# A change to a kernel

A Trainium2 kernel in raw Bass. Each change is traced through the code before it is run; then its result is given, and at the end why.

## The inputs

From the reference program:

~~~python
kernel_name = 'mk_recurrent_d1_jaxref_r8_47ee75'
~~~

The reference program's inputs, by name, type and shape:

~~~text
L0_attn_x: float32 [4, 512, 256]
L0_attn_log_decay: float32 [16]
L0_attn_Wq: float32 [256, 256]
L0_attn_Wk: float32 [256, 256]
L0_attn_Wv: float32 [256, 256]
L0_attn_Wo: float32 [256, 256]
L0_attn_Wg1: float32 [256, 16]
L0_attn_Wg2: float32 [16, 256]
L0_attn_norm_w: float32 [256]
L0_ffn_input2: float32 [256, 256]
L0_ffn_scale: float32 []
L0_ffn_scale1: float32 []
~~~

## The kernel

This version passes the check below. Parts that the changes do not touch are left out, as marked.

~~~python
from contextlib import ExitStack
import concourse.bass as bass
from concourse import mybir
F32 = mybir.dt.float32
F32R = mybir.dt.float32r
BF16 = mybir.dt.bfloat16
I32 = mybir.dt.int32
ALU = mybir.AluOpType
ACT = mybir.ActivationFunctionType
AX_X = mybir.AxisListType.X
P = 128
EPS = 1e-5
def layer_kernel(nc, x, log_decay, Wq, Wk, Wv, Wo, Wg1, Wg2, norm_w, W2, scale, scale1, out):
    B, N, D = x.shape
    H = log_decay.shape[0]
    E = D // H
    NB = N // P
    KH = D // P
    HH = H // KH
    C = P // 2
    GR = Wg1.shape[1]
    S = 2
    T = S * P
# ... lines 24 to 30 stand in the diff
    E4_OVER = (2.0 ** 127) / 232.0
    with ExitStack() as ctx:
        def sb(name, shape, dt=F32):
            return ctx.enter_context(nc.sbuf_tensor(name, shape, dt))
        def sem(name):
            return ctx.enter_context(nc.semaphore(name))
        x_sb = sb("x_sb", [P, B * NB, D])
# ... lines 38 to 55 left out
        scales = sb("scales", [P, 2])
        inv_scales = sb("inv_scales", [P, 2])
        descale = sb("descale", [P, 1])
        ld_row = sb("ld_row", [P, H])
        ld_col = sb("ld_col", [P, KH])
# ... lines 61 to 66 stand in the diff
        lag_decay = sb("lag_decay", [P, H, C])
        decay_mask = sb("decay_mask", [P, 4, 4 * C])
# ... lines 69 to 72 left out
        k_logdecay = sb("k_logdecay", [P, H])
        k_decay = sb("k_decay", [P, H])
        chunk_decay = sb("chunk_decay", [P, KH])
        own_head = sb("own_head", [P, HH])
# ... lines 77 to 83 stand in the diff
        table_load = sb("table_load", [P, 2])
        bn6 = sb("bn6", [P, S, 6])
# ... lines 86 to 88 left out
        rstd = sb("rstd", [P, 2, S])
        shift = sb("shift", [P, 2, S])
# ... lines 91 to 102 stand in the diff
        qd = sb("qd", [P, 2, KH, T])
        k_nat = sb("k_nat", [P, S, D])
        kd = sb("kd", [P, 2, S, D])
        kT = sb("kT", [P, 2, KH, T])
        v_par = sb("v_par", [P, 2, 2 * (W + E)])
# ... lines 108 to 110 left out
        probs = sb("probs", [P, 4, S, 4 * C])
        state_mid = sb("state_mid", [P, PAIRS, KH, S, 2 * E])
        state_end = sb("state_end", [P, PAIRS, KH, S, 2 * E])
        own_mid = sb("own_mid", [P, 2, KH, S, 2 * E])
# ... lines 115 to 126 stand in the diff
        b_s = ctx.enter_context(nc.psum_tensor("b_s", [P, 1024], F32))
        b_o = ctx.enter_context(nc.psum_tensor("b_o", [P, 1024], F32))
        b_x = ctx.enter_context(nc.psum_tensor("b_x", [P, 512], F32))
# ... lines 130 to 142 stand in the diff
        ps_last = [b_q[:, 0:D], b_k[:, 0:D]]
        ps_k = b_k[:].rearrange("p (s n) -> p s n", s=S)
# ... lines 145 to 147 left out
        ps_spread = b_v[:, 0:KH * P].rearrange("p (k t) -> p k t", k=KH)
        s_x = [sem(f"x_loaded_{n}") for n in range(4)]
# ... lines 150 to 154 left out
        s_ld = sem("log_decay_loaded")
        s_small = sem("small_loaded")
        s_pool = sem("pool_constants")
# ... lines 158 to 163 stand in the diff
        s_g1w = sem("wg1_stack_ready")
# ... lines 165 to 172 left out
        s_shift = sem("rstd_shift_ready")
        s_xn = sem("xn_ready")
        s_xTps = sem("xT_in_psum")
        s_xThi = sem("xT_hi_ready")
        s_y4 = sem("e4_y_ready")
        s_xTlo = sem("xT_lo_ready")
        s_exp = sem("e4_exp_ready")
        s_e4 = sem("e4_magic_ready")
        s_e4sum = sem("e4_sum_ready")
        s_e4q = sem("e4_q_ready")
        s_over = sem("e4_over_ready")
        s_xqT = sem("xqT_ready")
        s_qps = sem("q_in_psum")
        s_q = sem("q_silu_ready")
        s_qpar = sem("q_par_ready")
# ... lines 188 to 190 left out
        s_kd = sem("kd_ready")
        s_kTps = sem("kT_in_psum")
        s_kT = sem("kT_ready")
# ... lines 194 to 197 left out
        s_v = sem("v_ready")
        s_gateps = sem("gate_in_psum")
        s_gate = sem("gate_tanh_ready")
        s_ffnps = sem("ffn_in_psum")
        s_ffn = sem("ffn_silu_ready")
        s_score = sem("scores_in_psum")
        s_probs = sem("probs_ready")
        s_u = sem("state_steps_in_psum")
# ... lines 206 to 210 left out
        s_og = sem("og_ready")
        s_sq = sem("og_sq_ready")
        s_sum = sem("head_sums_in_psum")
        s_rs = sem("og_rs_steps")
        s_spread = sem("rs_spread_ready")
        s_rsps = sem("rs_in_psum")
        s_on = sem("on_ready")
# ... lines 218 to 224 left out
        def need(eng, s, v):
            if v > 0:
                eng.wait_ge(s, v)
        def known(n):
            return 0 <= n < STEPS
        def pair(n):
            return n % PAIRS
        def pos(n):
            return n // PAIRS
        def x_tiles(n):
            first = S * NB * pair(n) + pos(n)
            return slice(first, first + NB + 1, NB)
# ... lines 237 to 240 left out
        x_v = x.rearrange("b (c p) d -> p (b c) d", p=P)
# ... lines 242 to 244 left out
        def _(sp):
            def load_w(n, w):
                sp.dma_start(w_f32[:, n], w.rearrange("(k p) n -> p k n", p=P)).then_inc(s_w[n], 16)
            sp.dma_start(x_sb[:, x_tiles(0), :], x_v[:, x_tiles(0), :]).then_inc(s_x[0], 16)
# ... lines 249 to 260 stand in the diff
                    sp.dma_start(x_sb[:, b * NB + 1:b * NB + NB, :], x_v[:, b * NB + 1:b * NB + NB, :]).then_inc(s_x[2 + p], 16)
            sp.dma_start(wo_f32[:], Wo.rearrange("(k p) n -> p k n", p=P)).then_inc(s_wo, 16)
            for kk in range(KH):
                sp.dma_start(nw_col[:, kk:kk + 1], norm_w[kk * P:kk * P + P].unsqueeze(1)).then_inc(s_wo, 16)
# ... lines 265 to 267 left out
            last = x_tiles(STEPS - 1)
# ... lines 269 to 275 left out
        def _(pool):
            g = nc.gpsimd
            def norm_factors(n):
                u = n % 2
                pool.wait_ge(s_mv, n + 1)
                g.tensor_tensor(var_eps[:], mean_var[:, u, :, 1], eps_col[:], ALU.add).then_inc(s_ve, 1)
                g.tensor_tensor(neg_mean[:], mean_var[:, u, :, 0], minus_one[:], ALU.mult).then_inc(s_ve, 1)
                pool.wait_ge(s_ve, 3 * n + 1)
                need(pool, s_xn, n - 1)
                g.tensor_tensor(rstd[:, u], var_eps[:], minus_half[:], ALU.pow).then_inc(s_ve, 1)
                pool.wait_ge(s_ve, 3 * n + 3)
# ... lines 287 to 293 stand in the diff
            def decay_q(n):
                pool.wait_ge(s_q, n + 1)
                need(pool, s_ops, n - 1)
                g.tensor_tensor(qd[:, n % 2].rearrange("p k (s t) -> p k s t", s=S), q_silu[:].rearrange("p k (s t) -> p k s t", s=S),
                                q_decay[:].unsqueeze(2).broadcast_to([P, KH, S, P]), ALU.mult).then_inc(s_qd, 1)
# ... lines 299 to 306 left out
            def own_state_mid(n):
                pool.wait_ge(s_mid, mids(n))
                need(pool, s_ops, n - 1)
                keep_own(own_mid[:, n % 2], state_mid[:, pair(n)]).then_inc(s_ownmid, 1)
            def own_state_end(n):
                if pos(n) == NB - 1:
                    return
# ... lines 314 to 324 stand in the diff
                g.tensor_tensor(y[:, n % 2], sg[:].rearrange("p (s d) -> p s d", s=S), x_sb[:, x_tiles(n), :], ALU.add).then_inc(s_y, 1)
            g.iota(pos_row[:], pattern=[[0, 2], [1, C]], base=1, channel_multiplier=0, allow_small_or_imprecise_dtypes=True).then_inc(s_pool, 1)
            g.iota(lag[:], pattern=[[1, C]], base=0, channel_multiplier=-1, allow_small_or_imprecise_dtypes=True).then_inc(s_pool, 1)
# ... lines 328 to 334 stand in the diff
            g.affine_select(out=ident[:], in_=ident[:], compare_op=ALU.not_equal, fill=1.0, base=0,
                            pattern=[[-1, P]], channel_multiplier=1).then_inc(s_pool, 1)
            g.memset(ones_row[:], 1.0).then_inc(s_pool, 1)
            pool.wait_ge(s_pool, 7)
# ... lines 339 to 347 left out
            g.affine_select(out=own_head[:], in_=own_head[:], compare_op=ALU.is_ge, fill=0.0, base=E - 1,
                            pattern=[[E, HH]], channel_multiplier=-1).then_inc(s_pool, 1)
            norm_factors(0)
            g.memset(wg1_a[:].bitcast(F32), 0.0).then_inc(s_pool, 1)
            g.memset(wg1_b[:].bitcast(F32), 0.0).then_inc(s_pool, 1)
# ... lines 353 to 358 stand in the diff
                pool.wait_ge(s_pool, 16 + c)
# ... lines 360 to 366 stand in the diff
            pool.wait_ge(s_w2q, 3)
            g.tensor_tensor(w2_m[:], w2_y[:], w2_f32[:], ALU.add).then_inc(s_w2sum, 1)
            round_y(0)
# ... lines 370 to 385 stand in the diff
                    decay_k(n + 1)
                if known(n + 3):
                    norm_factors(n + 3)
        @block.scalar
        def _(act):
            a = nc.scalar
            def normalise(n):
                u = n % 2
                act.wait_ge(s_shift, n + 1)
                need(act, s_xTps, n - 1)
                tiles = x_tiles(n)
                a.activation(xn[:, u, 0], x_sb[:, tiles.start, :], ACT.Identity, bias=shift[:, u, 0:1], scale=rstd[:, u, 0:1])
                a.activation(xn[:, u, 1], x_sb[:, tiles.start + NB, :], ACT.Identity, bias=shift[:, u, 1:2],
                             scale=rstd[:, u, 1:2]).then_inc(s_xn, 1)
            def high_xT(n):
                act.wait_ge(s_xTps, n + 1)
# ... lines 402 to 421 stand in the diff
                need(act, s_kd, n)
# ... lines 423 to 429 left out
            def high_g1(n):
                act.wait_ge(s_g1ps, n + 1)
                need(act, s_gateps, n)
                a.activation(g1T[:], ps_g1T, ACT.Copy).then_inc(s_g1hi, 1)
            def gate(n):
                act.wait_ge(s_gateps, n + 1)
                need(act, s_og, n - 1)
                dst = gate_tanh[:, n % 2].rearrange("p c (z t) -> p z c t", z=KH * S)
                src = ps_gate.rearrange("p k (s c t) -> p (k s) c t", s=S, c=2)
                a.activation(dst, src, ACT.Tanh, scale=0.5).then_inc(s_gate, 1)
            def silu_ffn(n):
                act.wait_ge(s_ffnps, n + 1)
                need(act, s_sg, n - 2)
# ... lines 443 to 449 stand in the diff
                need(act, s_sum, n)
                a.activation(og_sq[:], og[:], ACT.Square).then_inc(s_sq, 1)
# ... lines 452 to 492 stand in the diff
                if known(n + 2) and n > 0:
# ... lines 494 to 514 stand in the diff
                    find_over(1)
                    act.wait_ge(s_dvec, 7)
                    silu_ffn(0)
                if known(n + 2):
# ... lines 519 to 529 left out
        def _(dve):
            v = nc.vector
            def stats(n):
                dve.wait_ge(s_x[n] if n < PAIRS else s_x[2 + pair(n)], 16 if n < PAIRS else 32)
                tiles = x_tiles(n)
                for s in range(S):
                    v.bn_stats(bn6[:, s], x_sb[:, tiles.start + NB * s, :]).then_inc(s_bn, 1)
                need(dve, s_shift, n - 1)
                for s in range(S):
                    dve.wait_ge(s_bn, S * n + s + 1)
                    mv = v.bn_aggr(mean_var[:, n % 2, s], bn6[:, s])
# ... lines 541 to 552 stand in the diff
                v.tensor_scalar(e4_magic[:], e4_exp[:], E4_MIN, E4_MAGIC, ALU.max, ALU.mult).then_inc(s_e4, 1)
# ... lines 554 to 568 stand in the diff
                dve.wait_ge(s_u, n + 1)
                need(dve, s_ownmid, n - PAIRS + 1)
                if pos(n) == 0:
                    v.tensor_copy(state_mid[:, p], ps_u[:, 0]).then_inc(s_mid, 1)
# ... lines 573 to 578 left out
            def add_state_end(n):
                if pos(n) == NB - 1:
                    return
                p = pair(n)
                dve.wait_ge(s_mid, mids(n))
                need(dve, s_ownend, n - PAIRS + 1)
                for half in range(KH):
                    st = v.scalar_tensor_tensor(out=state_end[:, p, half], in0=state_mid[:, p, half], scalar=chunk_decay[:, half:half + 1],
                                                in1=ps_u[:, 1, half], op0=ALU.mult, op1=ALU.add)
                st.then_inc(s_end, 1)
            def gate_o(n):
                dve.wait_ge(s_ops, n + 1)
                dve.wait_ge(s_gate, n + 1)
                need(dve, s_sq, n)
# ... lines 593 to 630 stand in the diff
                dve.wait_ge(s_ffn, n + 1)
                dve.wait_ge(s_y, n)
                cols = slice(s * D, s * D + D)
                v.tensor_tensor(sg[:, cols], ps_last[s], ffn_silu[:, n % 3, cols], ALU.mult).then_inc(s_lastsg, 1)
# ... lines 635 to 639 left out
            def product(n):
                dve.wait_ge(s_outps, S * (n + 1))
                dve.wait_ge(s_ffn, n + 1)
                need(dve, s_y, n)
                v.tensor_tensor(sg[:], b_q[:], ffn_silu[:, n % 3], ALU.mult).then_inc(s_sg, 1)
# ... lines 645 to 664 stand in the diff
            v.tensor_tensor(own_block[:], own_head[:].rearrange("p (a b) -> p a b", b=2)[:, :, 0],
                            own_head[:].rearrange("p (a b) -> p a b", b=2)[:, :, 1], ALU.add)
# ... lines 667 to 675 stand in the diff
            dve.wait_ge(s_wg1, 16)
            dve.wait_ge(s_pool, 14)
            g1_cols = slice(0, 96)
# ... lines 679 to 688 left out
            v.tensor_scalar(w2_y[:], w2_f32[:], scales[:, 1:2], None, ALU.mult).then_inc(s_w2q, 1)
            dve.wait_ge(s_w2q, 1)
# ... lines 691 to 698 stand in the diff
            v.tensor_copy(wg2_hi[low_rows], wg2_f32[low_rows]).then_inc(s_g2w, 1)
            for r in (0, 1, 3):
                rows = slice(32 * r, 32 * r + GR)
# ... lines 702 to 738 stand in the diff
                    dve.wait_ge(s_w2q, 5)
                    v.scalar_tensor_tensor(out=w2_fp8[:], in0=w2_over[:], scalar=0.0, in1=w2_q[:], op0=ALU.mult, op1=ALU.add).then_inc(s_w2q, 1)
                if nxt:
                    put_nan(n + 1)
                if known(n + 3):
                    stats(n + 3)
                if known(n + 2):
                    low_xT(n + 2)
                if cur:
# ... lines 748 to 758 stand in the diff
                add_x_last(s)
        @block.tensor
        def _(pe):
# ... lines 762 to 771 stand in the diff
                mm.then_inc(s_xTps, 1)
            def project_q(n):
                u = n % 2
                pe.wait_ge(s_xThi, n + 1)
                need(pe, s_sg, n - 2)
                for part in (w_hi, w_lo):
                    for half in range(KH):
                        for kk in range(KH):
                            t.matmul(ps_q[:, half], part[:, 0, kk, half * P:half * P + P], xT_hi[:, u, kk],
                                     start=(part is w_hi and half == 0 and kk == 0), stop=False, skip_group_check=True)
                pe.wait_ge(s_xTlo, n + 1)
                for half in range(KH):
                    for kk in range(KH):
                        mm = t.matmul(ps_q[:, half], w_hi[:, 0, kk, half * P:half * P + P], xT_lo[:, u, kk],
                                      start=False, stop=(kk == KH - 1), skip_group_check=True)
                mm.then_inc(s_qps, 1)
            def project_nat(n, s, dst, w):
                u = n % 2
                tok = slice(s * P, s * P + P)
# ... lines 791 to 802 left out
            def project_v(n, s):
                if s == 0 and n > 0:
                    pe.wait_ge(s_g1lo, n + 1)
                mm = project_nat(n, s, ps_v, 2)
                if s == S - 1:
                    mm.then_inc(s_vps, 1)
            def project_g1(n):
                u = n % 2
                pe.wait_ge(s_v, max(n, 1))
                if n == 2:
                    pe.wait_ge(s_dvec, 8)
                for kk in range(KH):
                    t.matmul(ps_g1T, wg1_a[:, kk], xT_hi[:, u, kk], start=(kk == 0), stop=False)
                for kk in range(KH):
                    mm = t.matmul(ps_g1T, wg1_b[:, kk], xT_lo[:, u, kk], start=False, stop=(kk == KH - 1))
                mm.then_inc(s_g1ps, 1)
            def gate(n):
                pe.wait_ge(s_g1lo, n + 1)
                pe.wait_ge(s_probs, 4 * max(n, 1))
                need(pe, s_gate, n)
                for half in range(KH):
# ... lines 824 to 830 stand in the diff
                    for kk in range(KH):
                        mm = t.matmul(ps_ffn[:, s], xqT[:, n % 2, kk, s * P:s * P + P], w2_fp8[:, kk],
                                      start=(s == 0 and kk == 0), stop=(kk == KH - 1), skip_group_check=True)
                mm.then_inc(s_ffnps, 1)
            def transpose_k(n):
                pe.wait_ge(s_k, n + 1)
                for s in range(S):
# ... lines 838 to 881 stand in the diff
                    return
# ... lines 883 to 899 left out
            def from_chunk(n, half, s):
# ... lines 901 to 904 left out
                for par in range(2):
                    for r in range(4):
                        for c in range(2):
                            rows = slice(c * C, c * C + C)
# ... lines 909 to 911 left out
                            mm = t.matmul(ps_o[32 * r:32 * r + 32, c, z:z + C], v_par[rows, u, blk:blk + 2 * E],
                                          probs[rows, r, s, i:i + C],
                                          start=(c == 0 and pos(n) == 0 and half == 0 and s == 0 and par == 0),
                                          stop=(par == 1), skip_group_check=True)
                if half == KH - 1 and s == S - 1:
# ... lines 917 to 922 stand in the diff
                            j = 2 * s + c
                            z = (half * S + s) * C
                            mm = t.matmul(ps_sum[32 * j:32 * j + 32], head_sum[:, half, 0:32], og_sq[:, c, z:z + C],
                                          start=(half == 0), stop=(half == KH - 1), skip_group_check=True)
# ... lines 927 to 934 stand in the diff
                mm.then_inc(s_rsps, 1)
            def project_o(n):
                pe.wait_ge(s_on, n + 1)
                if known(n + 2):
                    pe.wait_ge(s_qpar, 2 * (n + 3))
                for s in range(S):
                    dst = ps_out[:, s] if n < STEPS - 1 else ps_last[s]
                    for kk in range(KH):
                        mm = t.matmul(dst, on[:, kk, s * P:s * P + P], wo_scaled[:, kk], start=(kk == 0 and (s == 0 or n == STEPS - 1)),
                                      stop=(kk == KH - 1), skip_group_check=True)
                    mm.then_inc(s_outps, 1)
            def keep_warm(count):
                for _ in range(count):
                    t.matmul(ps_score[1][:, 0:P], ident[:], ident[:], start=True, stop=True)
# ... lines 949 to 956 left out
            project_k(0, 1)
# ... lines 958 to 1001 stand in the diff
                if cur:
                    from_chunk(n, 0, 0)
                if known(n + 2):
# ... lines 1005 to 1009 left out
                if n == 0:
                    pe.wait_ge(s_v, 2)
                    pe.wait_ge(s_hsum, 1)
                    for half in range(KH):
                        mm = t.transpose(ps_spread[:, half], head_sum[:, half], ident[:])
# ... lines 1015 to 1051 left out
~~~

## The check

Each version is built for the chip and then run in the instruction-level simulator with its race detector on. The run must end, and the outputs must be finite and agree with the reference within bounds. A version can fail by a data race, a semaphore race, a deadlock, NaN or inf, wrong values, a read of memory that it has not written, or a refusal by the build. The simulator fills memory that was never written with NaN and refuses most reads of bytes that still belong to an earlier tile.

## Change 1, to the kernel above

~~~diff
--- before.py
+++ after.py
@@ -24,7 +24,7 @@
     W = KH * T
     PAIRS = B // S
     STEPS = PAIRS * NB
-    RS_STEPS = 11
+    RS_STEPS = 13
     assert (P, NB, KH, HH, E, GR, PAIRS) == (128, 4, 2, 8, 16, 16, 2)
     E4_MIN = 2.0 ** -6
     E4_MAGIC = 1.5 * 2.0 ** 20
@@ -61,6 +61,7 @@
         ident = sb("ident", [P, P])
         ones_row = sb("ones_row", [P, HH])
         ld_units = sb("ld_units", [P, H])
+        ld_own = sb("ld_own", [P, KH, HH])
         lag = sb("lag", [P, C])
         lag_clamped = sb("lag_clamped", [P, C])
         lag_logdecay = sb("lag_logdecay", [P, H, C])
@@ -77,7 +78,7 @@
         head_parity = sb("head_parity", [P, 2])
         own_block = sb("own_block", [P, 4])
         head_sum = sb("head_sum", [P, KH, P])
-        head_spread = sb("head_spread", [P, KH, P])
+        head_spread = sb("head_spread", [P, KH, P], F32R)
         minus_half = sb("minus_half", [P, 2])
         minus_one = sb("minus_one", [P, 2])
         eps_col = sb("eps_col", [P, 2])
@@ -91,12 +92,11 @@
         xn = sb("xn", [P, 2, S, D])
         xT_hi = sb("xT_hi", [P, 2, KH, T], F32R)
         xT_lo = sb("xT_lo", [P, 2, KH, T], F32R)
-        e4_y = sb("e4_y", [P, W])
+        e4_y = sb("e4_y", [P, 2, W])
         e4_exp = sb("e4_exp", [P, W])
         e4_magic = sb("e4_magic", [P, W])
         e4_sum = sb("e4_sum", [P, W])
         e4_q = sb("e4_q", [P, W], BF16)
-        e4_over = sb("e4_over", [P, W], BF16)
         xqT = sb("xqT", [P, 2, KH, T], BF16)
         q_silu = sb("q_silu", [P, KH, T])
         q_par = sb("q_par", [P, 2, 2, KH, T])
@@ -115,12 +115,9 @@
         own_end = sb("own_end", [P, 2, PAIRS, KH, S, 2 * E])
         og = sb("og", [P, 2, 4 * C])
         og_sq = sb("og_sq", [P, 2, 4 * C])
-        rs_seed = sb("rs_seed", [P, 1], I32)
-        og_var = sb("og_var", [P, C])
-        og_y2 = sb("og_y2", [P, C])
-        og_half = sb("og_half", [P, C])
         og_rs = sb("og_rs", [P, C])
-        rs_spread = sb("rs_spread", [P, 4, C])
+        rs_hi = sb("rs_hi", [P, C], F32R)
+        rs_spread = sb("rs_spread", [P, 4, C], F32R)
         on = sb("on", [P, KH, T])
         sg = sb("sg", [P, S * D])
         y = sb("y", [P, 2, S, D])
@@ -130,13 +127,14 @@
         b_q = ctx.enter_context(nc.psum_tensor("b_q", [P, 512], F32))
         b_k = ctx.enter_context(nc.psum_tensor("b_k", [P, 512], F32))
         b_v = ctx.enter_context(nc.psum_tensor("b_v", [P, 512], F32))
-        ps_score = [b_s[:, 0:512], b_s[:, 512:1024]]
+        ps_score = [b_s[:, 0:512], b_s[:, 512:1024], b_o[:, 0:512], b_o[:, 512:1024]]
+        ps_over = b_s[:, 0:W]
         ps_ffn = b_s[:, 0:512].rearrange("p (s n) -> p s n", s=S)
         ps_gate = b_s[:, 512:1024].rearrange("p (k t) -> p k t", k=KH)
         ps_o = b_o[:].rearrange("p (c z) -> p c z", c=2)[:, :, 0:256]
         ps_u = b_o[:].rearrange("p (c z) -> p c z", c=2)[:, :, 256:384].rearrange("p c (k s e) -> p c k s e", k=KH, s=S)
-        ps_sum = b_o[:, 256:256 + C]
         ps_xT = b_x[:].rearrange("p (k t) -> p k t", k=KH)
+        ps_sum, rs_var, rs_half, rs_err, rs_full, rs_pair = (b_x[:, m * C:m * C + C] for m in range(6))
         ps_rs = b_x[:].rearrange("p (k t) -> p k t", k=KH)
         ps_q = b_q[:].rearrange("p (k t) -> p k t", k=KH)
         ps_out = b_q[:].rearrange("p (s n) -> p s n", s=S)
@@ -158,6 +156,7 @@
         s_dvec = sem("dve_constants")
         s_actc = sem("act_constants")
         s_pec = sem("pe_constants")
+        s_ldown = sem("own_log_decay_ready")
         s_hsum = sem("head_sum_ready")
         s_whi = sem("w_hi_ready")
         s_wlo = sem("w_lo_ready")
@@ -249,12 +248,14 @@
             load_w(0, Wq)
             load_w(1, Wk)
             load_w(2, Wv)
+            sp.dma_start(ld_row[:], log_decay.unsqueeze(0).broadcast_to([P, H])).then_inc(s_ld, 16)
+            sp.dma_start(x_sb[:, x_tiles(1), :], x_v[:, x_tiles(1), :]).then_inc(s_x[1], 16)
+            sp.dma_start(scales[:, 0:1], scale.unsqueeze(0).broadcast_to([P, 1])).then_inc(s_small, 16)
             sp.dma_start(wg1_f32[:], Wg1.rearrange("(k p) n -> p k n", p=P)).then_inc(s_wg1, 16)
-            sp.dma_start(x_sb[:, x_tiles(1), :], x_v[:, x_tiles(1), :]).then_inc(s_x[1], 16)
+            sp.dma_start(scales[:, 1:2], scale1.unsqueeze(0).broadcast_to([P, 1])).then_inc(s_small, 16)
             for r in range(4):
                 sp.dma_start(wg2_f32[32 * r:32 * r + GR, :], Wg2).then_inc(s_wg2, 16)
             sp.dma_start(w2_f32[:], W2.rearrange("(k p) n -> p k n", p=P)).then_inc(s_w2, 16)
-            sp.wait_ge(s_x[1], 16)
             for p in range(PAIRS):
                 for s in range(S):
                     b = S * p + s
@@ -287,7 +288,7 @@
                 g.tensor_tensor(shift[:, u], neg_mean[:], rstd[:, u], ALU.mult).then_inc(s_shift, 1)
             def round_y(n):
                 pool.wait_ge(s_e4, n + 1)
-                g.tensor_tensor(e4_sum[:], e4_y[:], e4_magic[:], ALU.add).then_inc(s_e4sum, 1)
+                g.tensor_tensor(e4_sum[:], e4_y[:, n % 2], e4_magic[:], ALU.add).then_inc(s_e4sum, 1)
                 pool.wait_ge(s_e4sum, n + 1)
                 need(pool, s_xqT, n)
                 g.tensor_tensor(e4_q[:], e4_sum[:], e4_magic[:], ALU.subtract).then_inc(s_e4q, 1)
@@ -314,11 +315,6 @@
                 pool.wait_ge(s_end, ends(n))
                 need(pool, s_ops, n - PAIRS + 1)
                 keep_own(own_end[:, pos(n) % 2, pair(n)], state_end[:, pair(n)]).then_inc(s_ownend, 1)
-            def spread_rs(n):
-                pool.wait_ge(s_rs, RS_STEPS * (n + 1))
-                need(pool, s_rsps, n)
-                g.tensor_tensor(rs_spread[:], og_rs[:].unsqueeze(1).broadcast_to([P, 4, C]),
-                                own_block[:].unsqueeze(2).broadcast_to([P, 4, C]), ALU.mult).then_inc(s_spread, 1)
             def add_x(n):
                 pool.wait_ge(s_sg, n + 1)
                 need(pool, s_stored[n % 2], 16 * (n // 2))
@@ -328,7 +324,6 @@
             g.iota(pos_col64[:], pattern=[[0, 1]], base=2 * C - 1, channel_multiplier=-1, allow_small_or_imprecise_dtypes=True).then_inc(s_pool, 1)
             g.memset(minus_half[:], -0.5)
             g.memset(minus_one[:], -1.0)
-            g.memset(rs_seed[:], 0x5F3759DF)
             g.memset(eps_col[:], EPS).then_inc(s_pool, 1)
             g.memset(ident[:], 0.0).then_inc(s_pool, 1)
             pool.wait_ge(s_pool, 5)
@@ -353,6 +348,8 @@
             g.memset(head_sum[:], 0.0).then_inc(s_pool, 1)
             g.memset(wg2_stack[:].bitcast(F32), 0.0).then_inc(s_pool, 1)
             g.memset(v_par[:, 0], 0.0).then_inc(s_pool, 1)
+            norm_factors(1)
+            pool.wait_ge(s_shift, 2)
             pool.wait_ge(s_actc, 5)
             dm = decay_mask[:].rearrange("p r (i c) -> p (r i) c", i=4)
             for c in range(2):
@@ -360,7 +357,7 @@
                 g.affine_select(out=dm[c * C:c * C + C], in_=lag_decay[c * C:c * C + C], compare_op=ALU.is_ge,
                                 fill=0.0, base=0, pattern=[[0, H], [1, C]], channel_multiplier=-1).then_inc(s_pool, 1)
             pool.wait_ge(s_pool, 18)
-            norm_factors(1)
+            pool.wait_ge(s_dvec, 5)
             decay_k(0)
             decay_q(0)
             g.memset(v_par[:, 1], 0.0).then_inc(s_pool, 1)
@@ -370,16 +367,15 @@
             norm_factors(2)
             for n in range(STEPS + 2):
                 nxt, cur, back = known(n + 1), known(n), known(n - 1)
+                if n == 0:
+                    own_state_mid(0)
+                    own_state_end(0)
                 if nxt:
                     round_y(n + 1)
                     decay_q(n + 1)
-                if back and n < STEPS:
-                    spread_rs(n - 1)
                 if known(n - 2) and n < STEPS + 1:
                     add_x(n - 2)
-                if cur:
-                    if n == 0:
-                        pool.wait_ge(s_dvec, 5)
+                if cur and n > 0:
                     own_state_mid(n)
                     own_state_end(n)
                 if nxt:
@@ -402,20 +398,23 @@
                 need(act, s_vps, n - 1)
                 a.activation(xT_hi[:, n % 2], ps_xT, ACT.Copy).then_inc(s_xThi, 1)
             def scale_y(n):
-                need(act, s_e4sum, n)
-                a.activation(e4_y[:].rearrange("p (k t) -> p k t", k=KH), ps_xT, ACT.Copy, scale=scales[:, 0:1]).then_inc(s_y4, 1)
+                act.wait_ge(s_xTlo, n + 1)
+                need(act, s_e4sum, n - 1)
+                a.activation(e4_y[:, n % 2].rearrange("p (k t) -> p k t", k=KH), ps_xT, ACT.Copy, scale=scales[:, 0:1]).then_inc(s_y4, 1)
             def silu_q(n):
                 act.wait_ge(s_qps, n + 1)
                 need(act, s_qd, n)
                 a.activation(q_silu[:], ps_q, ACT.Silu).then_inc(s_q, 1)
             def silu_q_parity(n):
-                need(act, s_score, 4 * (n - 1))
+                need(act, s_score, n - 1)
                 for par in range(2):
                     a.activation(q_par[:, n % 2, par], ps_q, ACT.Silu, scale=head_parity[:, par:par + 1]).then_inc(s_qpar, 1)
             def find_over(n):
                 act.wait_ge(s_e4q, n + 1)
+                act.wait_ge(s_probs, 4 * max(n, 1))
+                need(act, s_ffn, n - 1)
                 need(act, s_xqT, n)
-                a.activation(e4_over[:], e4_q[:], ACT.Copy, scale=E4_OVER).then_inc(s_over, 1)
+                a.activation(ps_over, e4_q[:], ACT.Copy, scale=E4_OVER).then_inc(s_over, 1)
             def silu_k(n):
                 act.wait_ge(s_kps, n + 1)
                 need(act, s_kTps, n)
@@ -443,7 +442,7 @@
                 a.activation(ffn_silu[:, n % 3], ps_score[0], ACT.Silu, scale=descale[:, 0:1]).then_inc(s_ffn, 1)
             def copy_kT(n):
                 act.wait_ge(s_kTps, n + 1)
-                need(act, s_score, 4 * (n - 1))
+                need(act, s_score, n - 1)
                 a.activation(kT[:, n % 2], ps_kT, ACT.Copy).then_inc(s_kT, 1)
             def square_o(n):
                 act.wait_ge(s_og, n + 1)
@@ -452,41 +451,34 @@
             def high_w(n):
                 act.wait_ge(s_w[n], 16)
                 a.activation(w_hi[:, n], w_f32[:, n], ACT.Copy).then_inc(s_whi, 1)
-            act.dma_start(ld_row[:], log_decay.unsqueeze(0).broadcast_to([P, H])).then_inc(s_ld, 16)
-            for half in range(KH):
-                act.dma_start(ld_col[:, half:half + 1],
-                              log_decay[half * HH:half * HH + HH].unsqueeze(1).broadcast_to([HH, E])).then_inc(s_small, 16)
-            act.dma_start(scales[:, 0:1], scale.unsqueeze(0).broadcast_to([P, 1])).then_inc(s_small, 16)
-            act.dma_start(scales[:, 1:2], scale1.unsqueeze(0).broadcast_to([P, 1])).then_inc(s_small, 16)
             act.wait_ge(s_pool, 4)
             a.activation(table_load[:, 0:1], eps_col[:, 0:1], ACT.Exp)
-            act.wait_ge(s_small, 64)
+            high_w(0)
+            high_w(1)
+            high_w(2)
+            normalise(0)
+            act.wait_ge(s_dvec, 1)
             for half in range(KH):
                 a.activation(q_decay[:, half], pos_row[:].rearrange("p b c -> p (b c)"), ACT.Exp,
                              scale=ld_col[:, half:half + 1]).then_inc(s_actc, 1)
             a.activation(chunk_decay[:], ld_col[:], ACT.Exp, scale=float(C)).then_inc(s_actc, 1)
-            act.wait_ge(s_dvec, 1)
             a.activation(k_decay[:], k_logdecay[:], ACT.Exp).then_inc(s_actc, 1)
-            high_w(0)
-            high_w(1)
-            normalise(0)
+            high_xT(0)
             act.wait_ge(s_dvec, 3)
             a.activation(lag_decay[:], lag_logdecay[:], ACT.Exp).then_inc(s_actc, 1)
-            high_xT(0)
-            high_w(2)
             a.activation(table_load[:, 1:2], eps_col[:, 0:1], ACT.Silu)
-            act.wait_ge(s_xTlo, 1)
+            act.wait_ge(s_small, 32)
             scale_y(0)
             silu_k(0)
+            normalise(1)
             act.wait_ge(s_qps, 1)
             act.wait_ge(s_dvec, 5)
             silu_q_parity(0)
-            normalise(1)
             copy_kT(0)
+            high_xT(1)
             act.wait_ge(s_pool, 16)
             silu_v(0)
             silu_q(0)
-            high_xT(1)
             scale_y(1)
             for n in range(STEPS):
                 nxt, cur = known(n + 1), known(n)
@@ -494,21 +486,22 @@
                     normalise(n + 2)
                 if nxt:
                     silu_q(n + 1)
+                    if n > 0:
+                        high_g1(n + 1)
                     silu_q_parity(n + 1)
                     if n == 0:
                         high_g1(0)
-                        find_over(0)
-                    else:
-                        find_over(n + 1)
                     silu_k(n + 1)
                     if n == 0:
                         normalise(2)
+                        find_over(0)
                         gate(0)
                         act.wait_ge(s_w2q, 4)
                         a.activation(w2_over[:], w2_q[:], ACT.Copy, scale=E4_OVER).then_inc(s_w2q, 1)
-                    high_g1(n + 1)
-                    if n == 0:
+                        high_g1(1)
                         act.wait_ge(s_pool, 19)
+                    else:
+                        find_over(n + 1)
                     silu_v(n + 1)
                     gate(n + 1)
                 if n == 0:
@@ -541,12 +534,11 @@
                 mv.then_inc(s_mv, 1)
             def low_xT(n):
                 dve.wait_ge(s_xThi, n + 1)
-                need(dve, s_y4, n + 1 if n > 0 else 0)
                 need(dve, s_vps, n - 1)
                 v.tensor_tensor(xT_lo[:, n % 2], ps_xT, xT_hi[:, n % 2].bitcast(F32), ALU.subtract).then_inc(s_xTlo, 1)
             def exponent(n):
                 dve.wait_ge(s_y4, n + 1)
-                v.tensor_scalar(e4_exp[:].bitcast(I32), e4_y[:].bitcast(I32), 0x7F800000, None, ALU.bitwise_and).then_inc(s_exp, 1)
+                v.tensor_scalar(e4_exp[:].bitcast(I32), e4_y[:, n % 2].bitcast(I32), 0x7F800000, None, ALU.bitwise_and).then_inc(s_exp, 1)
             def magic(n):
                 dve.wait_ge(s_exp, n + 1)
                 need(dve, s_e4q, n)
@@ -554,15 +546,15 @@
             def put_nan(n):
                 dve.wait_ge(s_over, n + 1)
                 need(dve, s_ffnps, n - 1)
-                v.scalar_tensor_tensor(out=xqT[:, n % 2].rearrange("p k t -> p (k t)"), in0=e4_over[:], scalar=0.0, in1=e4_q[:],
+                v.scalar_tensor_tensor(out=xqT[:, n % 2].rearrange("p k t -> p (k t)"), in0=ps_over, scalar=0.0, in1=e4_q[:],
                                        op0=ALU.mult, op1=ALU.add).then_inc(s_xqT, 1)
             def low_g1(n):
                 dve.wait_ge(s_g1hi, n + 1)
                 v.tensor_tensor(g1T[32:64], ps_g1T[32:64], g1T[32:64].bitcast(F32), ALU.subtract).then_inc(s_g1lo, 1)
             def mask(n, r):
-                dve.wait_ge(s_score, 4 * n + r + 1)
+                dve.wait_ge(s_score, n + 1)
                 need(dve, s_ops, n)
-                v.tensor_tensor(probs[:, r], ps_score[r % 2].rearrange("p (s z) -> p s z", s=S),
+                v.tensor_tensor(probs[:, r], ps_score[r].rearrange("p (s z) -> p s z", s=S),
                                 decay_mask[:, r].unsqueeze(1).broadcast_to([P, S, 4 * C]), ALU.mult).then_inc(s_probs, 1)
             def add_state_mid(n):
                 p = pair(n)
@@ -593,38 +585,34 @@
                 need(dve, s_on, n)
                 v.scalar_tensor_tensor(out=og[:], in0=gate_tanh[:, n % 2], scalar=1.0, in1=ps_o,
                                        op0=ALU.add, op1=ALU.mult).then_inc(s_og, 1)
-            def rsqrt(n, first, last):
-                for m in range(first, last):
-                    if m == 0:
-                        dve.wait_ge(s_sum, n + 1)
-                    else:
-                        dve.wait_ge(s_rs, RS_STEPS * n + m)
-                    if m == 1:
-                        need(dve, s_spread, n)
-                    if m == 0:
-                        ins = v.tensor_scalar(og_var[:], ps_sum, 2.0 / E, 4.0 * EPS, ALU.mult, ALU.add)
-                    elif m == 1:
-                        ins = v.scalar_tensor_tensor(out=og_rs[:].bitcast(I32), in0=og_var[:].bitcast(I32), scalar=-0.5,
-                                                     in1=rs_seed[:].broadcast_to([P, C]), op0=ALU.mult, op1=ALU.add)
-                    elif m % 3 == 2:
-                        ins = v.scalar_tensor_tensor(out=og_y2[:], in0=og_rs[:], scalar=1.0, in1=og_rs[:], op0=ALU.mult, op1=ALU.mult)
-                    elif m % 3 == 0:
-                        ins = v.scalar_tensor_tensor(out=og_half[:], in0=og_y2[:], scalar=-0.5, in1=og_var[:], op0=ALU.mult, op1=ALU.mult)
-                    else:
-                        ins = v.scalar_tensor_tensor(out=og_rs[:], in0=og_half[:], scalar=1.5, in1=og_rs[:], op0=ALU.add, op1=ALU.mult)
-                    ins.then_inc(s_rs, 1)
+            def rsqrt(n):
+                dve.wait_ge(s_sum, n + 1)
+                v.tensor_scalar(rs_var, ps_sum, 2.0 / E, 4.0 * EPS, ALU.mult, ALU.add).then_inc(s_rs, 1)
+                dve.wait_ge(s_rs, RS_STEPS * n + 1)
+                v.tensor_scalar(og_rs[:].bitcast(I32), rs_var.bitcast(I32), -0.5, float(0x5F3759DF), ALU.mult, ALU.add).then_inc(s_rs, 1)
+                for m in range(3):
+                    dve.wait_ge(s_rs, RS_STEPS * n + 3 * m + 2)
+                    v.scalar_tensor_tensor(out=rs_half, in0=og_rs[:], scalar=-0.5, in1=rs_var, op0=ALU.mult, op1=ALU.mult).then_inc(s_rs, 1)
+                    dve.wait_ge(s_rs, RS_STEPS * n + 3 * m + 3)
+                    v.tensor_tensor(rs_err, rs_half, og_rs[:], ALU.mult).then_inc(s_rs, 1)
+                    dve.wait_ge(s_rs, RS_STEPS * n + 3 * m + 4)
+                    v.scalar_tensor_tensor(out=og_rs[:] if m < 2 else rs_full, in0=rs_err, scalar=1.5, in1=og_rs[:],
+                                           op0=ALU.add, op1=ALU.mult).then_inc(s_rs, 1)
+                dve.wait_ge(s_rs, RS_STEPS * n + 11)
+                v.tensor_copy(rs_hi[:], rs_full).then_inc(s_rs, 1)
+                dve.wait_ge(s_rs, RS_STEPS * n + 12)
+                v.scalar_tensor_tensor(out=rs_pair, in0=rs_hi[:].bitcast(F32), scalar=head_parity[:, 1:2], in1=rs_full,
+                                       op0=ALU.mult, op1=ALU.subtract).then_inc(s_rs, 1)
+                dve.wait_ge(s_rs, RS_STEPS * n + 13)
+                need(dve, s_rsps, n)
+                v.tensor_tensor(rs_spread[:], rs_pair.unsqueeze(1).broadcast_to([P, 4, C]),
+                                own_block[:].unsqueeze(2).broadcast_to([P, 4, C]), ALU.mult).then_inc(s_spread, 1)
             def head_norm(n):
                 dve.wait_ge(s_rsps, n + 1)
                 dve.wait_ge(s_og, n + 1)
                 need(dve, s_outps, S * n)
                 v.tensor_tensor(on[:].rearrange("p k (s c t) -> p (k s) c t", s=S, c=2), og[:].rearrange("p c (z t) -> p z c t", z=KH * S),
                                 ps_rs.rearrange("p k (s c t) -> p (k s) c t", s=S, c=2), ALU.mult).then_inc(s_on, 1)
-            def spread_last():
-                n = STEPS - 1
-                dve.wait_ge(s_rs, RS_STEPS * (n + 1))
-                dve.wait_ge(s_rsps, n)
-                v.tensor_tensor(rs_spread[:], og_rs[:].unsqueeze(1).broadcast_to([P, 4, C]),
-                                own_block[:].unsqueeze(2).broadcast_to([P, 4, C]), ALU.mult).then_inc(s_spread, 1)
             def product_last(s):
                 n = STEPS - 1
                 dve.wait_ge(s_outps, n * S + s + 1)
@@ -645,20 +633,23 @@
             def low_w(n):
                 dve.wait_ge(s_whi, n + 1)
                 v.tensor_tensor(w_lo[:, n], w_f32[:, n], w_hi[:, n].bitcast(F32), ALU.subtract).then_inc(s_wlo, 1)
+            stats(0)
+            low_w(0)
             dve.wait_ge(s_ld, 16)
-            dve.wait_ge(s_pool, 9)
+            dve.wait_ge(s_pool, 11)
+            for half in range(KH):
+                v.tensor_tensor(ld_own[:, half], own_head[:], ld_row[:, half * HH:half * HH + HH], ALU.mult).then_inc(s_ldown, 1)
+            dve.wait_ge(s_ldown, KH)
+            v.tensor_reduce(ld_col[:], ld_own[:], AX_X, ALU.add)
             v.tensor_scalar(k_logdecay[:], ld_row[:], pos_col[:, 0:1], None, ALU.mult).then_inc(s_dvec, 1)
             v.tensor_copy(ld_units[:].rearrange("p (r k q) -> p r k q", r=4, k=2),
                           ld_row[:].rearrange("p (k r q) -> p r k q", k=2, r=4))
             dve.wait_ge(s_lag, 1)
             v.tensor_scalar(lag_clamped[:], lag[:], 0.0, None, ALU.max).then_inc(s_dvec, 1)
-            stats(0)
             dve.wait_ge(s_dvec, 2)
             v.tensor_tensor(lag_logdecay[:], lag_clamped[:].unsqueeze(1).broadcast_to([P, H, C]),
                             ld_units[:].unsqueeze(2).broadcast_to([P, H, C]), ALU.mult).then_inc(s_dvec, 1)
-            low_w(0)
             low_w(1)
-            dve.wait_ge(s_pool, 11)
             v.tensor_reduce(head_parity[:, 0:1], own_head[:].rearrange("p (a b) -> p a b", b=2)[:, :, 0], AX_X, ALU.add).then_inc(s_dvec, 1)
             dve.wait_ge(s_dvec, 4)
             v.tensor_scalar(head_parity[:, 1:2], head_parity[:, 0:1], -1.0, 1.0, ALU.mult, ALU.add).then_inc(s_dvec, 1)
@@ -667,9 +658,7 @@
             low_xT(0)
             low_w(2)
             stats(1)
-            exponent(0)
-            magic(0)
-            dve.wait_ge(s_small, 64)
+            dve.wait_ge(s_small, 32)
             v.reciprocal(inv_scales[:], scales[:]).then_inc(s_dvec, 1)
             dve.wait_ge(s_dvec, 6)
             v.tensor_scalar(descale[:], inv_scales[:, 0:1], inv_scales[:, 1:2], None, ALU.mult).then_inc(s_dvec, 1)
@@ -691,8 +680,6 @@
             v.tensor_scalar(w2_m[:].bitcast(I32), w2_y[:].bitcast(I32), 0x7F800000, None, ALU.bitwise_and).then_inc(s_w2q, 1)
             dve.wait_ge(s_w2q, 2)
             v.tensor_scalar(w2_f32[:], w2_m[:], E4_MIN, E4_MAGIC, ALU.max, ALU.mult).then_inc(s_w2q, 1)
-            low_xT(1)
-            stats(2)
             dve.wait_ge(s_wg2, 64)
             dve.wait_ge(s_pool, 15)
             low_rows = slice(64, 64 + GR)
@@ -702,37 +689,38 @@
                 v.tensor_copy(wg2_stack[rows], wg2_f32[rows]).then_inc(s_g2w, 1)
             dve.wait_ge(s_g2w, 1)
             v.tensor_tensor(wg2_stack[low_rows], wg2_f32[low_rows], wg2_hi[low_rows].bitcast(F32), ALU.subtract).then_inc(s_g2w, 1)
+            low_xT(1)
             dve.wait_ge(s_pool, 18)
             dve.wait_ge(s_actc, 5)
             for n in range(0, STEPS + 1):
                 nxt, cur, back = known(n + 1), known(n), known(n - 1)
-                if back:
-                    rsqrt(n - 1, 0, 4)
+                if back and nxt:
+                    rsqrt(n - 1)
+                if cur:
+                    mask(n, 2)
+                    mask(n, 3)
+                if nxt and n > 0:
+                    low_g1(n + 1)
                 if cur:
                     mask(n, 0)
                     mask(n, 1)
                 if n == 0:
-                    exponent(1)
-                    magic(1)
-                if back:
-                    rsqrt(n - 1, 4, RS_STEPS)
-                if not cur:
-                    spread_last()
-                if cur:
-                    mask(n, 2)
-                    mask(n, 3)
-                if n == 0:
+                    exponent(0)
+                    magic(0)
                     low_g1(0)
+                    stats(2)
                 if cur:
                     add_state_mid(n)
+                    add_state_end(n)
+                if back and not nxt:
+                    rsqrt(n - 1)
                 if n == 0:
                     dve.wait_ge(s_w2sum, 1)
                     v.scalar_tensor_tensor(out=w2_q[:], in0=w2_f32[:], scalar=-1.0, in1=w2_m[:], op0=ALU.mult, op1=ALU.add).then_inc(s_w2q, 1)
                     put_nan(0)
-                if nxt:
-                    low_g1(n + 1)
-                if cur:
-                    add_state_end(n)
+                    low_g1(1)
+                    exponent(1)
+                    magic(1)
                 if back:
                     head_norm(n - 1)
                 if n == 0:
@@ -748,11 +736,11 @@
                     gate_o(n)
                 if n == 0:
                     dve.wait_ge(s_pec, 1)
-                    v.tensor_copy(head_spread[:], ps_spread).then_inc(s_dvec, 1)
+                    v.tensor_scalar(head_spread[:], ps_spread, -2.0, None, ALU.mult).then_inc(s_dvec, 1)
                 if known(n + 2):
                     exponent(n + 2)
                     magic(n + 2)
-                if back and n < STEPS:
+                if back and cur:
                     product(n - 1)
             for s in range(S):
                 product_last(s)
@@ -762,10 +750,11 @@
             t = nc.tensor
             def transpose_x(n):
                 pe.wait_ge(s_xn, n + 1)
+                if n == 1:
+                    pe.wait_ge(s_y4, 1)
                 need(pe, s_on, n - 2)
-                if n == 1:
-                    pe.wait_ge(s_xTlo, 1)
-                    pe.wait_ge(s_y4, 1)
+                if n == 2:
+                    pe.wait_ge(s_y4, 2)
                 for s in range(S):
                     for kk in range(KH):
                         mm = t.transpose(ps_xT[:, kk, s * P:s * P + P], xn[:, n % 2, s, kk * P:kk * P + P], ident[:])
@@ -824,7 +813,7 @@
                     mm = t.matmul(ps_gate[:, half], wg2_stack[:, half * P:half * P + P], g1T[:], start=(half == 0), stop=True, skip_group_check=True)
                 mm.then_inc(s_gateps, 1)
             def ffn(n):
-                pe.wait_ge(s_xqT, n + 1)
+                pe.wait_ge(s_xqT, max(n + 1, 2))
                 pe.wait_ge(s_probs, 4 * max(n, 1))
                 need(pe, s_ffn, n)
                 for s in range(S):
@@ -838,44 +827,38 @@
                     for kk in range(KH):
                         mm = t.transpose(ps_kT[:, kk, s * P:s * P + P], k_nat[:, s, kk * P:kk * P + P], ident[:])
                 mm.then_inc(s_kTps, 1)
-            def scores(n, first):
+            def scores(n):
                 u = n % 2
-                if first == 0:
-                    pe.wait_ge(s_kT, n + 1)
-                    pe.wait_ge(s_qpar, 2 * (n + 1))
-                    if n > 0:
-                        pe.wait_ge(s_ffn, n + 1)
-                        pe.wait_ge(s_gate, n + 1)
-                else:
-                    pe.wait_ge(s_probs, 4 * n + 2)
+                pe.wait_ge(s_kT, n + 1)
+                pe.wait_ge(s_qpar, 2 * (n + 1))
+                if n > 0:
+                    pe.wait_ge(s_ffn, n + 1)
+                    pe.wait_ge(s_gate, n + 1)
+                    pe.wait_ge(s_og, n)
                 for s in range(S):
                     for half in range(KH):
                         for c in range(2):
-                            for r in range(first, first + 2):
+                            for r in range(4):
                                 rows = slice(32 * r, 32 * r + 32)
                                 tok = slice(s * P + c * C, s * P + c * C + C)
                                 cols = slice((s * KH + half) * 2 * C, (s * KH + half + 1) * 2 * C)
-                                mm = t.matmul(ps_score[r % 2][c * C:c * C + C, cols], kT[rows, u, half, tok],
+                                mm = t.matmul(ps_score[r][c * C:c * C + C, cols], kT[rows, u, half, tok],
                                               q_par[rows, u, :, half, tok], start=True, stop=True, skip_group_check=True)
-                                if (s, half, c) == (S - 1, KH - 1, 1):
-                                    mm.then_inc(s_score, 1)
-            def state_steps(n, half):
+                mm.then_inc(s_score, 1)
+            def state_steps(n):
                 u = n % 2
-                if half == 0:
-                    pe.wait_ge(s_kd, n + 1)
-                    pe.wait_ge(s_v, n + 1)
-                    need(pe, s_og, n)
-                    if n > 0:
-                        pe.wait_ge(s_rs, RS_STEPS * (n - 1) + 1)
-                for s in range(S):
-                    for r in range(4):
-                        for c in range(2):
-                            rows = slice(c * C, c * C + C)
-                            heads = v_par[rows, u].rearrange("p (q z) -> p q z", q=2)[:, :, 0:W].rearrange("p q (a z) -> p a q z", a=H)
-                            mm = t.matmul(ps_u[32 * r:32 * r + 32, c, half, s], kd[rows, u, s, half * P + 32 * r:half * P + 32 * r + 32],
-                                          heads[:, s * HH + half * 4 + r, :, 0:E], start=True, stop=True, skip_group_check=True)
-                if half == KH - 1:
-                    mm.then_inc(s_u, 1)
+                pe.wait_ge(s_kd, n + 1)
+                pe.wait_ge(s_v, n + 1)
+                pe.wait_ge(s_probs, 4 * n + 2)
+                for half in range(KH):
+                    for s in range(S):
+                        for r in range(4):
+                            for c in range(2 if pos(n) < NB - 1 else 1):
+                                rows = slice(c * C, c * C + C)
+                                heads = v_par[rows, u].rearrange("p (q z) -> p q z", q=2)[:, :, 0:W].rearrange("p q (a z) -> p a q z", a=H)
+                                mm = t.matmul(ps_u[32 * r:32 * r + 32, c, half, s], kd[rows, u, s, half * P + 32 * r:half * P + 32 * r + 32],
+                                              heads[:, s * HH + half * 4 + r, :, 0:E], start=True, stop=True, skip_group_check=True)
+                mm.then_inc(s_u, 1)
             def from_state(n, c):
                 u = n % 2
                 if c == 0 and pos(n) == 0:
@@ -917,6 +900,8 @@
                     mm.then_inc(s_ops, 1)
             def head_sums(n):
                 pe.wait_ge(s_sq, n + 1)
+                pe.wait_ge(s_y4, min(n + 3, STEPS))
+                need(pe, s_on, n)
                 for half in range(KH):
                     for s in range(S):
                         for c in range(2):
@@ -927,8 +912,6 @@
                 mm.then_inc(s_sum, 1)
             def spread_rs(n):
                 pe.wait_ge(s_spread, n + 1)
-                if known(n + 2):
-                    pe.wait_ge(s_xTlo, n + 3)
                 for half in range(KH):
                     mm = t.matmul(ps_rs[:, half], head_spread[:, half], rs_spread[:].rearrange("p j t -> p (j t)"),
                                   start=(half == 0), stop=True, skip_group_check=True)
@@ -958,44 +941,39 @@
             pe.wait_ge(s_wlo, 3)
             project_v(0, 0)
             project_v(0, 1)
+            transpose_x(1)
             transpose_k(0)
-            transpose_x(1)
             for n in range(0, STEPS + 1):
                 nxt, cur, back = known(n + 1), known(n), known(n - 1)
                 if cur:
-                    scores(n, 0)
+                    scores(n)
                 if nxt:
                     project_q(n + 1)
-                if cur:
-                    scores(n, 2)
                 if n == 0:
                     pe.wait_ge(s_g1w, 3)
                     project_g1(0)
+                elif nxt:
+                    project_g1(n + 1)
                 if nxt:
                     project_k(n + 1, 0)
-                if cur:
-                    state_steps(n, 0)
-                if nxt:
                     project_k(n + 1, 1)
                 if cur:
-                    state_steps(n, 1)
+                    state_steps(n)
                 if n == 0:
                     pe.wait_ge(s_g2w, 5)
                     gate(0)
-                if nxt:
-                    project_g1(n + 1)
+                    project_g1(1)
                 if back:
+                    if not cur:
+                        keep_warm(8)
                     spread_rs(n - 1)
                 if nxt:
                     project_v(n + 1, 0)
+                    project_v(n + 1, 1)
+                    gate(n + 1)
                 if cur:
                     from_state(n, 0)
-                if nxt:
-                    project_v(n + 1, 1)
-                if cur:
                     from_state(n, 1)
-                if nxt:
-                    gate(n + 1)
                 if n == 0:
                     pe.wait_ge(s_w2q, 6)
                     ffn(0)
~~~

### Trace

1. The hunks in order.
- RS_STEPS goes 11→13.
- `ld_own` is new. `head_spread`, `rs_hi` and `rs_spread` are F32R. `e4_y` has two slots. `e4_over`, `rs_seed`, `og_var`, `og_y2` and `og_half` are gone.
- PSUM: scores use b_s and b_o (4 banks), `ps_over` is b_s bank 0, and `ps_sum` plus the rs scratch are slices of b_x.
- DMAs: ld_row and scales move to SP; ld_col is computed; s_small totals 32; the `s_x[1]` throttle is gone.
- Pool: spread_rs is gone, norm_factors(1) and own_state(0) come earlier.
- ACT: scale_y waits on s_xTlo; find_over writes PSUM; s_score units become one per step; setup is reordered.
- DVE: new rsqrt including the spread; masks run 2,3,0,1; low_g1, exponent and magic move.
- PE: transpose_x, ffn, scores, state_steps, head_sums and spread_rs waits change; loop order changes.

2. rsqrt counts. The var write gives 1, the seed 2. m=0 waits 2,3,4 and reaches 5; m=1 waits 5,6,7 and reaches 8; m=2 waits 8,9,10 and reaches 11. The copy waits 11 and gives 12; `rs_pair` waits 12 and gives 13. That equals RS_STEPS=13, so step n+1 starts at the right base.

3. Do these DVE instructions take two PSUM inputs, which the Trainium skill's PSUM page says reads the second as zeros? `rs_half` has og_rs (SBUF) and rs_var (PSUM). `rs_err` has rs_half (PSUM) and og_rs. The update has rs_err and og_rs. `rs_pair` has rs_hi (SBUF) and rs_full. The spread has rs_pair and own_block (SBUF). put_nan has ps_over and e4_q (SBUF). One PSUM input each; writes to PSUM are 4-byte.

4. Arithmetic. half=-0.5·y·var, err=half·y, (err+1.5)·y is Newton's step. rs_pair = parity1·hi − full: −full on even 16-groups, −(full−hi) on odd ones. F32R rounding makes the first −hi. head_spread is −2 times the old weight. The old result summed two duplicate rows per head with weight w; `2.0 / E` beside `4.0 * EPS` and the (tanh+1) gate means w=0.5. New: −1·(−hi) −1·(−lo) = full, provided duplicates lie 16 rows apart. The head_sum fill is left out; 16 heads in columns 0:32 fit that layout, but no printed line proves it.

5. b_x ownership. head_sums(n) waits `s_y4 >= min(n+3, STEPS)`: scale_y(n+2) is done, and it waited on xTlo n+3, itself after xThi. So xT(n+2) is fully read. `need(pe, s_on, n)` covers head_norm(n-1) reading ps_rs. n=0: y4≥3; n=5: 8; n=7: min(10,8)=8. transpose_x(n+3) needs s_on≥n+1, after head_norm(n). transpose_x(1) waits y4 1, transpose_x(2) waits y4 2. spread_rs(n) overwrites scratch only after s_spread. No ACT access falls inside the rsqrt window.

6. b_s bank 0. find_over(n) needs probs 4·max(n,1). find_over(2) at n=1 waits probs 8, with scores(1) already behind s_ffn 2. ffn(n) waits xqT max(n+1,2), so ffn(0) cannot write before put_nan(1) has read ps_over(1). find_over(1) waits xqT 1, after put_nan(0). Every writer is held behind the previous reader. Threshold: e4_q 448 gives below 2·2^127, 480 gives inf, also in fp32.

7. b_o. scores(n) waits s_og≥n, so ps_o(n-1) is read, and ps_u(n-1) was read earlier on DVE. state_steps waits probs 4n+2; masks 2 and 3 come first, exactly the b_o banks. Each r has its own bank, so row tiles do not share one. The single increment on the last matmul is sound because matmuls complete in program order.

8. Bits in bank 1 when pos=3 skips c=1: the last score matmuls start=True on columns 384:512 and clear the rest of their quadrants, so columns 0:256 stay clear for from_state. The skipped ps_u half is unread, as add_state_end returns.

9. Semaphore scale. s_score is n+1 in mask and n-1 in copy_kT and silu_q_parity: slot n%2 was used by n-2, whose count is n-1. Uses in left-out lines cannot be checked.

10. Setup. ld_own reads own_head after s_pool 11 and ld_row after s_ld 16; summing over 8 heads gives log_decay[half·8+p//16], the old DMA's value. ACT reads ld_col after s_dvec 1, incremented by a later instruction on the FIFO DVE queue. s_small: two DMAs, 32, waits 32. s_dvec order stays 1..8.

11. Deadlock at the start? ACT normalise(1) needs shift 2: Pool norm_factors(1) now precedes its actc wait, and stats(1) needs only low_xT(0) and low_w(2). transpose_x(1) needs that plus y4 1, then transpose_k(0), copy_kT(0), high_xT(1). DVE low_xT(1) precedes the loop, so scale_y(1) passes.

12. Step 0. Masks; exponent(0), magic(0); low_g1(0) after high_g1(0), which needs project_g1(0). stats(2) feeds Pool norm_factors(2), then ACT normalise(2), find_over(0), gate(0). put_nan(0) needs over 1. low_g1(1) needs high_g1(1), after w2_over, which needs w2q 4, issued before put_nan(0). PE project_g1(1) follows gate(0). project_v(1), gate(1), then ACT find_over(1) needs round_y(1): magic(1) and xqT 1. put_nan(1) releases ffn(0), then silu_ffn(0). scale_y(2) meets low_xT(2) after put_nan(1). No cycle.

13. Middle n=3. rsqrt(2) needs sum 3, from the printed old placement before masks. low_g1(4) between masks needs high_g1(4): project_g1(4) waits s_v 4, done at n=2, and follows scores(3) only. find_over(4) waits probs 16, after low_g1(4). state_steps(3) waits probs 14. spread_rs(2) follows; head_norm(2), low_xT(5), gate_o(3).

14. Last trips. n=7: `back and not nxt` places rsqrt(6) after the state adds. n=8: rsqrt(7), keep_warm on b_s bank 1 after from_chunk(7), whose probs wait is left out; spread_rs(7), head_norm(7).

15. e4_y slots: scale_y(n) needs e4sum n-1, so round_y(n-2) has read its slot. og_rs is now DVE only, so the dropped s_spread wait inside rsqrt has no use left. SBUF growth is some 600 bytes against an unformable total.

16. Weighing: no fault stands. The riskiest access is head_sums into b_x, closed by `pe.wait_ge(s_y4, min(n + 3, STEPS))` with `need(pe, s_on, n)`. What remains is the unseen head_sum layout and hidden waits. The forecast is a pass.

Verdict before the run: it passes the check (chance of passing: 77 in 100).

### Result

The version failed with a data race.

~~~text
PsumBankConflict: PSUM bank conflict (core 0): PE WRITE(b_q) and the earlier Activation READ(b_q) both use PSUM bank 5, partitions 0-31, and nothing orders them: the earlier instruction is Activation instruction #23 and engine PE is only synchronized with Activation instructions through #21.
Prior Instruction I-379 : ACT Activation wait:S[q_in_psum]>=1 out=[dt.float32@q_silu_set:[[512, 128], [1, 512]]] in=[dt.float32@b_q_set:[[512, 128], [1, 512]], 0, 1, 0] func=ActivationFunctionType.Silu  update:S[q_silu_ready]++1
Current Instruction I-1499 :  PE Matmult wait:S[xT_hi_ready]>=2 out=[dt.float32@b_q_set:[[512, 128], [1, 256]]] in=[dt.float32r@xT_hi_set+512:[[1024, 128], [1, 256]], dt.float32r@w_hi_set:[[1536, 128], [1, 128]]] start_tensor_calc=True stop_tensor_calc=False tile_size=(128, 128) tile_position=(0, 0) 
~~~

## Trying a fix

The message sets a PE matmul writing b_q after `s_xThi` >= 2, which is `project_q(1)`, against Activation #23, the `Silu` of b_q into `q_silu`, which is `silu_q(0)`. PE is ordered only through Activation #21. Before the change `high_xT(1)` followed `silu_q(0)`, so that wait also covered the read. The change moved `high_xT(1)` ahead of `silu_v(0)` and `silu_q(0)`. `scores(0)` waits for `silu_q_parity(0)`, which is earlier still, so nothing holds the matmul back. A repair has to order `project_q(1)` after `silu_q(0)`. A wait on `s_q` in `project_q` keeps the early `high_xT(1)`. Later steps need nothing more: there `silu_q` precedes `silu_q_parity`, whose count `scores` awaits. For b_v, `project_g1(0)` already waits `s_v` 1.

~~~diff
--- before.py
+++ after.py
@@ -762,4 +762,5 @@
             def project_q(n):
                 u = n % 2
+                need(pe, s_q, n)
                 pe.wait_ge(s_xThi, n + 1)
                 need(pe, s_sg, n - 2)
~~~

`project_q(n)` now starts after `silu_q(n - 1)`, so b_q is read before it is overwritten. `silu_q(0)` needs `project_q(0)` and, through `silu_v(0)`, likely only `project_v(0)` and the Pool constants, all ahead of `project_q(1)`; no cycle appears. The next increment of `s_q` follows `project_q(n)` through `s_qps`, so its count is safe. A second fault may remain in the b_o handover, where `from_state` has left-out waits. A pass is more likely. Chance of passing: 79 in 100.

The patched version passed the check.

The pass confirms that ordering `project_q(1)` after `silu_q(0)` removes the reported race and that nothing else fails in the check; the patched version was not run on a chip. It is a cure, and keeps the early `high_xT(1)`. Since ScalarE runs in order, the wait also holds `project_q(1)` behind `silu_v(0)`, which stands ahead of `silu_q(0)`. Another place to mend is the ACT setup: with `silu_q(0)` ahead of `silu_q_parity(0)`, as in the later steps, the `s_qpar` wait of `scores(0)` would cover the read; that version was not run. That `ps_v` and `ps_g1T` lie in b_v, and what `silu_v(0)` waits for, were guesses at left-out lines.

## Why change 1 failed

The rule: of the compute work on an in-order engine, a wait on the increment of one of its compute instructions covers what is queued up to that instruction, with whatever that work had itself waited for, and nothing queued later.

The message names the bank rule and the PSUM page of the Trainium skill agrees: a TensorE write and a ScalarE read on one bank and quadrant collide, giving error 1004 and mostly wrong read data. A chip would be harmed when they overlap, and a late read would fetch q(1).

The trace in hindsight. Step 11 fell short. It wrote the new order around `high_xT(1)` only as "transpose_k(0), copy_kT(0), high_xT(1)" and asked it about deadlock alone. It never asked which reads the old place of `high_xT(1)` had been covering. Steps 5 to 7 traced ownership of b_x, b_s and b_o; no step visited b_q, and step 1 passed over the move as "setup is reordered". Step 13 also slipped: it says that `project_g1(4)` "follows scores(3) only", but `project_q(4)`, a writer of b_q, stands between them.

The printed code was enough. Listing the waits of `project_q(1)`, `s_xThi` 2 plus the `s_kT` 1 and `s_qpar` 2 inherited from `scores(0)`, and placing each increment in the new ACT order would have left the read of `ps_q` uncovered.

Step 16's "no fault stands" therefore rested on an incomplete list of banks. The 13 increments of `rsqrt` in step 2 and the `s_y4` values in step 5 hold. The head layout that step 4 left open is not a fault: the patched version keeps it and passes.

To carry over. When an increment such as that of `high_xT(1)` moves earlier on its engine, list every instruction that it moved ahead of. For each buffer or PSUM bank that those instructions use, check that the next conflicting access on another engine still has a wait covering that use, first trip included.
